# A change to a kernel

A Trainium2 kernel in Tile. Each change is traced through the code before it is run; then its result is given, and at the end why.

## The inputs

The reference program's inputs, by name, type and shape:

~~~text
L0_attn_x: float32 [4, 2048, 512]
L0_attn_ln_g: float32 [512]
L0_attn_ln_b: float32 [512]
L0_attn_W_qkv: float32 [512, 1536]
L0_attn_b_qkv: float32 [1536]
L0_attn_W_gate: float32 [512, 512]
L0_attn_b_gate: float32 [512]
L0_attn_W_proj: float32 [512, 512]
L0_attn_b_proj: float32 [512]
L0_ffn_U1: float32 [512, 128]
L0_ffn_V1: float32 [128, 2048]
L0_ffn_b1: float32 [2048]
L0_ffn_U2: float32 [2048, 128]
L0_ffn_V2: float32 [128, 512]
L0_ffn_b2: float32 [512]
~~~

## The kernel

This version passes the check below.

~~~python
from contextlib import ExitStack
import concourse.bass as bass
import concourse.tile as tile
from concourse import mybir
from concourse._compat import with_exitstack
from concourse.masks import make_identity, make_upper_triangular
F32 = mybir.dt.float32
I32 = mybir.dt.int32
AF = mybir.ActivationFunctionType
ALU = mybir.AluOpType
AX = mybir.AxisListType
P = 128
EPS = 1e-5
@with_exitstack
def tile_linear_attention_block(
    ctx: ExitStack,
    tc: tile.TileContext,
    x: bass.AP,
    ln_g: bass.AP,
    ln_b: bass.AP,
    w_qkv: bass.AP,
    b_qkv: bass.AP,
    w_gate: bass.AP,
    b_gate: bass.AP,
    w_proj: bass.AP,
    b_proj: bass.AP,
    u1: bass.AP,
    v1: bass.AP,
    b1: bass.AP,
    u2: bass.AP,
    v2: bass.AP,
    b2: bass.AP,
    out: bass.AP,
):
    nc = tc.nc
    B, T, D = x.shape
    DH = 32
    H = D // DH
    NK = D // P
    HG = P // DH
    FF = v1.shape[1]
    NF = FF // P
    R = u1.shape[1]
    NJ = 4
    BT = NJ * P
    NC = B * T // P
    NBLK = NC // NJ
    SEQ = T // P
    assert D == 512 and R == P and T % BT == 0
    xf = x.flatten_outer_dims()
    of = out.flatten_outer_dims()
    const = ctx.enter_context(tc.tile_pool(name="const", bufs=1))
    xp = ctx.enter_context(tc.tile_pool(name="xp", bufs=17))
    work = ctx.enter_context(tc.tile_pool(name="work", bufs=1))
    psum = ctx.enter_context(tc.tile_pool(name="psum", bufs=1, space=bass.MemoryType.PSUM))
    dram = ctx.enter_context(tc.tile_pool(name="dram", bufs=1, space=bass.MemoryType.DRAM))
    def bank(name):
        return psum.tile([P, 512], F32, tag="bank", bufs=6, name=name)
    x_of = {}
    def load_x(c):
        t = xp.tile([P, D], F32, tag="x", name=f"x_{c}")
        nc.sync.dma_start(t, xf[bass.ts(c, P), :])
        x_of[c] = t
    def columns(src, n, name, queue):
        t = const.tile([P, n], F32, tag=name, name=name)
        queue.dma_start(t, src.rearrange("(k p) -> p k", p=P))
        return t
    def weights(src, name, cols=1):
        k, n = src.shape[0] // P, src.shape[1]
        t = const.tile([P, k, n], F32, tag=name, name=name)
        step = max(1, k // 4)
        pieces = []
        for m in range(cols):
            at = slice(m * n // cols, (m + 1) * n // cols)
            for c in range(0, k, step):
                pieces.append(
                    lambda c=c, at=at: nc.sync.dma_start(
                        t[:, c : c + step, at],
                        src[c * P : (c + step) * P, at].rearrange("(k p) n -> p k n", p=P),
                    )
                )
        return t, pieces
    def load(pieces):
        for piece in pieces:
            piece()
    def row(src, tag, bufs, name, queue):
        t = work.tile([1, D], F32, tag=tag, bufs=bufs, name=name)
        queue.dma_start(t, src.unsqueeze(0))
        return t
    load_x(0)
    bg_one = row(b_gate, "a", 4, "bg_one", nc.scalar)
    bp_one = row(b_proj, "oT", 1, "bp_one", nc.scalar)
    b2_one = row(b2, "pT", 1, "b2_one", nc.scalar)
    b_col = columns(ln_b, NK, "b_col", nc.scalar)
    g_col = columns(ln_g, NK, "g_col", nc.scalar)
    wg, pieces = weights(w_gate, "wg")
    load(pieces)
    for c in range(1, NJ):
        load_x(c)
    wqkv, pieces = weights(w_qkv, "wqkv", cols=3)
    load(pieces[:NK])
    bqkv_one = [row(b_qkv[bass.ts(n, D)], "a", 4, f"bqkv_one_{n}", nc.sync) for n in range(3)]
    load(pieces[NK:])
    load_x(NJ)
    wp, pieces = weights(w_proj, "wp")
    load(pieces)
    load_x(NJ + 1)
    b1_col = columns(b1, NF, "b1_col", nc.sync)
    u1_sb, pieces = weights(u1, "u1_sb")
    load(pieces)
    v1_sb, pieces = weights(v1, "v1_sb")
    load(pieces)
    u2_sb, pieces = weights(u2, "u2_sb")
    load(pieces)
    v2_sb, pieces = weights(v2, "v2_sb")
    load(pieces)
    ident = const.tile([P, P], F32, tag="ident", name="ident")
    make_identity(nc, ident)
    causal = const.tile([P, P], F32, tag="causal", name="causal")
    make_upper_triangular(nc, causal, val=1.0, diag=True)
    own_head = const.tile([P, P], F32, tag="own_head", name="own_head")
    nc.gpsimd.memset(own_head, 0.0)
    for r in range(HG):
        nc.gpsimd.memset(own_head[r * DH : (r + 1) * DH, r * DH : (r + 1) * DH], 1.0)
    keep = const.tile([P, NK, P + 1], F32, tag="keep", name="keep")
    nc.gpsimd.memset(keep, 1.0)
    nc.gpsimd.memset(keep[:, :, 0:1], 0.0)
    eps_col = const.tile([P, 1], F32, tag="eps_col", name="eps_col")
    nc.gpsimd.memset(eps_col, EPS)
    first_root = const.tile([P, 1], F32, tag="first_root", name="first_root")
    nc.scalar.activation(first_root, eps_col, AF.Sqrt)
    def new_moments(name):
        return work.tile([P, NJ, nc.vector.BN_AGGR_DIM], F32, tag="mv", bufs=5, name=name)
    def moments(src, mv, j):
        st = work.tile([P, nc.vector.BN_STATS_DIM], F32, tag="st", bufs=3, name="st")
        nc.vector.bn_stats(st, src)
        nc.vector.bn_aggr(mv[:, j, :], st)
    def inverse_deviation(var, tag, name):
        n = var.shape[-1]
        sd = work.tile([P, NJ], F32, tag="sd", bufs=2, name=f"sd_{name}")
        nc.scalar.activation(sd[:, 0:n], var, AF.Sqrt, bias=eps_col)
        rs = work.tile([P, NJ], F32, tag=tag, bufs=5, name=f"{tag}_{name}")
        nc.vector.reciprocal(rs[:, 0:n], sd[:, 0:n])
        return rs[:, 0:n]
    def inverse_deviation_by_steps(var, tag, name):
        n = var.shape[-1]
        v = work.tile([P, NJ], F32, tag="newton_v", name=f"newton_v_{name}")[:, 0:n]
        nc.gpsimd.tensor_scalar_add(v, var, EPS)
        rs = work.tile([P, NJ], F32, tag=tag, bufs=5, name=f"{tag}_{name}")[:, 0:n]
        nc.gpsimd.tensor_scalar(
            rs.bitcast(I32), v.bitcast(I32), -0.5, float(0x5F3759DF), ALU.mult, ALU.add
        )
        t = work.tile([P, NJ], F32, tag="newton_t", name=f"newton_t_{name}")[:, 0:n]
        for _ in range(3):
            nc.gpsimd.tensor_mul(t, rs, rs)
            nc.gpsimd.tensor_mul(t, t, v)
            nc.gpsimd.tensor_scalar(t, t, -0.5, 1.5, ALU.mult, ALU.add)
            nc.gpsimd.tensor_mul(rs, rs, t)
        return rs
    def normalizer(mean, rs, name, engine):
        n = rs.shape[-1]
        shift = work.tile([P, NJ], F32, tag="shift", bufs=6, name=f"shift_{name}")[:, 0:n]
        engine.tensor_mul(shift, mean, rs)
        engine.tensor_scalar_mul(shift, shift, -1.0)
        return rs, shift
    def normalized(src, norm, j, name):
        t = work.tile([P, D], F32, tag="xn", bufs=2, name=name)
        rs, shift = norm
        nc.scalar.activation(
            t, src, AF.Identity, scale=rs[:, j : j + 1], bias=shift[:, j : j + 1]
        )
        return t
    def features_first(src, name):
        ps = bank(name)
        for k in range(NK):
            nc.tensor.transpose(ps[:, bass.ts(k, P)], src[:, bass.ts(k, P)], ident)
        return ps.rearrange("p (g t) -> p g t", t=P)
    NQ = P // DH
    def blocks(src, name):
        st = work.tile([P, NQ, NK, DH], F32, tag="blocks", bufs=3, name=f"blocks_{name}")
        nc.vector.transpose(
            st.rearrange("p j k t -> p k j t"), src.rearrange("p (k j m) -> p k j m", k=NK, m=DH)
        )
        return st
    back = []
    def transfers_back():
        while back:
            back.pop(0)()
    def turned_in_quarters(src, to, name):
        st = blocks(src, name)
        dr = dram.tile([P, NQ, P], F32, tag="dr", bufs=6, name=f"dr_{name}")
        nc.sync.dma_start(dr, st.rearrange("p j k t -> p j (k t)"))
        transfers_back()
        def read():
            for i in range(NQ):
                nc.sync.dma_start(
                    to[:, i].rearrange("p k t -> p (k t)"),
                    dr[i * DH : (i + 1) * DH].rearrange("m j f -> j m f"),
                )
        back.append(read)
    def turned(src, to, name):
        st = blocks(src, name)
        dr = dram.tile([DH, NQ, NK, NQ, DH], F32, tag="drn", bufs=2, name=f"drn_{name}")
        for i in range(NQ):
            nc.sync.dma_start(
                dr[:, :, :, i, :].rearrange("m j k t -> m (j k) t"),
                st[i * DH : (i + 1) * DH].rearrange("m j k t -> m (j k) t"),
            )
        transfers_back()
        back.append(
            lambda: nc.sync.dma_start(
                to.rearrange("p k t -> p (k t)"), dr.rearrange("m j k i t -> j m (k i t)")
            )
        )
    first_norm = {}
    def first_norm_factors(chunks, mv):
        at = slice(chunks[0] % NJ, chunks[-1] % NJ + 1)
        name = str(chunks[0])
        inverse, engine = inverse_deviation_by_steps, nc.gpsimd
        if chunks[0] < NJ:
            inverse, engine = inverse_deviation, nc.vector
        rs = inverse(mv[:, at, 1], "rs_o", name)
        norm = normalizer(mv[:, at, 0], rs, f"o{name}", engine)
        inner = work.tile([P, NJ], F32, tag="inner", bufs=2, name=f"inner_{name}")
        inner = inner[:, 0 : len(chunks)]
        engine.tensor_mul(inner, mv[:, at, 1], rs)
        engine.tensor_mul(inner, inner, rs)
        scale = inverse(inner, "scale", name)
        for n, c in enumerate(chunks):
            first_norm[c] = norm, n, scale[:, n : n + 1]
    xlT_of = {}
    def normalize_chunk(c):
        norm, n, _ = first_norm[c]
        xl = normalized(x_of[c], norm, n, f"xl_{c}")
        t = work.tile([P, NK, P], F32, tag="xlT", bufs=NJ, name=f"xlT_{c}")
        xlT_of[c] = t
        if c < NJ:
            nc.scalar.copy(t, features_first(xl, f"ps_xl_{c}"))
        else:
            turned(xl, t, f"xl_{c}")
    def project(c, w, col, name):
        ps = bank(name)
        for k in range(NK):
            nc.tensor.matmul(
                ps,
                xlT_of[c][:, k, :],
                w[:, k, col : col + D],
                start=(k == 0),
                stop=(k == NK - 1),
            )
        return ps
    def temp(name):
        return work.tile([P, D], F32, tag="tmp", bufs=2, name=name)
    def gate_of(c):
        ps = project(c, wg, 0, f"ps_g_{c}")
        gate = work.tile([P, D], F32, tag="gate", bufs=NJ, name=f"gate_{c}")
        nc.vector.tensor_add(gate, ps, bg_row)
        return gate
    def sigmoid_of(c, gate):
        total = work.tile([P, 1], F32, tag="total", bufs=NJ, name=f"total_{c}")
        nc.scalar.activation(gate, gate, AF.Sigmoid, accum_out=total)
        rg = work.tile([P, 1], F32, tag="rg", bufs=NJ, name=f"rg_{c}")
        return total, rg
    def gate_factor(total, rg):
        nc.vector.tensor_scalar(rg, total, 1.0 / D, EPS, ALU.mult, ALU.add)
        nc.vector.reciprocal(rg, rg)
    def squares_of(c, n, gate, rg):
        ps = project(c, wqkv, n * D, f"ps_qk_{c}_{n}")
        t = temp(f"qk_{c}_{n}")
        nc.vector.scalar_tensor_tensor(
            t, ps, first_norm[c][2], bqkv_row[:, n * D : (n + 1) * D], ALU.mult, ALU.add
        )
        nc.vector.scalar_tensor_tensor(t, t, 0.0, gate, ALU.max, ALU.mult)
        sq = work.tile([P, D], F32, tag="qk"[n], bufs=2, name=f"{'qk'[n]}_{c}")
        nc.scalar.activation(sq, t, AF.Square, scale=rg)
        if n == 0:
            nc.scalar.activation(sq, sq, AF.Identity, bias=eps_col)
        return sq
    def values_of(c):
        scale = first_norm[c][2]
        ps = project(c, wqkv, 2 * D, f"ps_v_{c}")
        v = work.tile([P, D], F32, tag="v", bufs=2, name=f"v_{c}")
        nc.vector.scalar_tensor_tensor(
            v, ps, scale, bqkv_row[:, 2 * D : 3 * D], ALU.mult, ALU.add
        )
        return v
    state = {"S": None, "sums": None, "bank": None}
    def turn_queries(c, q):
        qT = work.tile([P, NQ, NK, DH], F32, tag="qT", bufs=2, name=f"qT_{c}")
        turned_in_quarters(q, qT, f"q_{c}")
        return qT
    def turn_keys(c, k):
        t = work.tile([P, NQ, NK, DH], F32, tag="kq", name=f"kq_{c}")
        turned_in_quarters(k, t, f"k_{c}")
        nc.gpsimd.tensor_scalar_add(k, k, EPS)
        return t
    def sums_of(c, kq, qT):
        kT = work.tile([P, NK, P + 1], F32, tag="kT", bufs=2, name=f"kT_{c}")
        if c % SEQ == 0:
            nc.gpsimd.memset(kT[:, :, 0:1], 0.0)
        else:
            nc.gpsimd.tensor_copy(kT[:, :, 0:1], state["sums"][:, :, P : P + 1])
        nc.scalar.activation(
            kT[:, :, 1 : P + 1].rearrange("p k (i t) -> p k i t", t=DH),
            kq.rearrange("p i k t -> p k i t"),
            AF.Identity,
            bias=eps_col,
        )
        sums = work.tile([P, NK, P + 1], F32, tag="sums", bufs=2, name=f"sums_{c}")
        flat = "p g t -> p (g t)"
        nc.vector.tensor_tensor_scan(
            sums.rearrange(flat),
            keep.rearrange(flat),
            kT.rearrange(flat),
            0.0,
            ALU.mult,
            ALU.add,
        )
        state["sums"] = sums
        qs = work.tile([P, NK, P], F32, tag="qsum", name=f"qsum_{c}")
        nc.gpsimd.tensor_mul(
            qs.rearrange("p k (i t) -> p k i t", t=DH),
            qT.rearrange("p i k t -> p k i t"),
            sums[:, :, 1 : P + 1].rearrange("p k (i t) -> p k i t", t=DH),
        )
        return kT, qs
    def scores_of(c, qT, kT):
        ps = [bank(f"ps_a_{c}_{r}") for r in range(HG)]
        for g in range(NK):
            for r in range(HG):
                rows = slice(r * DH, (r + 1) * DH)
                nc.tensor.matmul(
                    ps[r][:, bass.ts(g, P)],
                    kT[rows, g, 1 : P + 1],
                    qT[rows, :, g, :],
                    start=True,
                    stop=True,
                )
        scores = []
        for r in range(HG):
            a = work.tile([P, NK, P], F32, tag="a", bufs=4, name=f"a_{c}_{r}")
            nc.vector.tensor_tensor(
                a,
                ps[r].rearrange("p (g t) -> p g t", t=P),
                causal.unsqueeze(1).to_broadcast([P, NK, P]),
                ALU.mult,
            )
            scores.append(a)
        return scores
    def inverse_denominators(c, qs):
        back = work.tile([P, H, DH], F32, tag="back", name=f"back_{c}")
        nc.vector.transpose(back.rearrange("p n d -> p (n d)"), qs.rearrange("p g t -> p (g t)"))
        den = work.tile([P, H], F32, tag="den", bufs=2, name=f"den_{c}")
        nc.vector.reduce_sum(den, back, axis=AX.X)
        nc.vector.tensor_scalar_add(den, den, EPS)
        nc.vector.reciprocal(den, den)
        inv = work.tile([P, NK, P], F32, tag="inv", bufs=2, name=f"inv_{c}")
        nc.vector.transpose(
            inv.rearrange("p g t -> p (g t)"), den.unsqueeze(2).to_broadcast([P, H, DH])
        )
        return inv
    def weighted(c, scores, qT, k, v, inv):
        S = state["S"]
        first = c % SEQ == 0
        num = bank(f"ps_n_{c}")
        if not first:
            for g in range(NK):
                nc.tensor.matmul(
                    num[:, bass.ts(g, P)],
                    S[:, g, :],
                    qT[:, :, g, :],
                    start=(g == 0),
                    stop=False,
                    skip_group_check=True,
                )
        for g in range(NK):
            for r in range(HG):
                h = g * HG + r
                nc.tensor.matmul(
                    num[r * DH : (r + 1) * DH, bass.ts(g, P)],
                    v[:, h * DH : (h + 1) * DH],
                    scores[r][:, g, :],
                    start=first and g == 0,
                    stop=True,
                    skip_group_check=True,
                )
        oT = work.tile([P, NK, P], F32, tag="oT", name=f"oT_{c}")
        nc.vector.tensor_tensor(oT, num.rearrange("p (g t) -> p g t", t=P), inv, ALU.mult)
        if c % SEQ != SEQ - 1:
            if first:
                state["bank"] = psum.tile([P, 512], F32, tag="S", name=f"ps_S_{c}")
            for g in range(NK):
                nc.tensor.matmul(
                    state["bank"][:, bass.ts(g, P)],
                    k[:, bass.ts(g, P)],
                    v[:, bass.ts(g, P)],
                    start=first and g == 0,
                    stop=True,
                    skip_group_check=True,
                )
            new = work.tile([P, NK, P], F32, tag="S", bufs=2, name=f"S_{c}")
            nc.vector.tensor_tensor(
                new,
                state["bank"].rearrange("p (g e) -> p g e", e=P),
                own_head.unsqueeze(1).to_broadcast([P, NK, P]),
                ALU.mult,
            )
            state["S"] = new
        return oT
    def project_out(c, oT, mv):
        ps = bank(f"ps_p_{c}")
        for g in range(NK):
            nc.tensor.matmul(ps, oT[:, g, :], wp[:, g, :], start=(g == 0), stop=(g == NK - 1))
        xt = x_of[c]
        nc.vector.tensor_add(xt, ps, xt)
        moments(xt, mv, c % NJ)
    x2T_of = {}
    def second_norm(b, chunks, mv):
        at = slice(chunks[0] % NJ, chunks[-1] % NJ + 1)
        name = str(chunks[0])
        rs = inverse_deviation_by_steps(mv[:, at, 1], "rs_f", name)
        norm = normalizer(mv[:, at, 0], rs, f"f{name}", nc.gpsimd)
        def normalize(n, c):
            if b not in x2T_of:
                x2T_of[b] = work.tile([P, NJ, NQ, NK, DH], F32, tag="x2T", name=f"x2T_{b}")
            xt = x_of[c]
            x2 = normalized(xt, norm, n, f"x2_{c}")
            nc.gpsimd.tensor_add(xt, xt, b2_row)
            to = x2T_of[b][:, c % NJ]
            def turn():
                if c == NC - 1:
                    nc.scalar.copy(
                        to.rearrange("p i k t -> p k i t"),
                        features_first(x2, f"ps_x2_{c}").rearrange("p k (i t) -> p k i t", t=DH),
                    )
                else:
                    turned_in_quarters(x2, to, f"x2_{c}")
            return turn
        return [lambda n=n, c=c: normalize(n, c) for n, c in enumerate(chunks)]
    def feed_forward(b):
        x2T = x2T_of.pop(b)
        held = {"h": {}}
        def down():
            ps = bank(f"ps_P_{b}")
            for k in range(NK):
                nc.tensor.matmul(
                    ps,
                    u1_sb[:, k, :],
                    x2T[:, :, :, k, :].rearrange("p j i t -> p (j i) t"),
                    start=(k == 0),
                    stop=(k == NK - 1),
                )
            held["p"] = work.tile([P, BT], F32, tag="pT", name=f"pT_{b}")
            nc.vector.tensor_copy(held["p"], ps)
            held["q"] = psum.tile([P, BT], F32, tag="acc", name=f"ps_Q_{b}")
        def hidden(f):
            ps = bank(f"ps_h_{b}_{f}")
            nc.tensor.matmul(ps, v1_sb[:, 0, bass.ts(f, P)], held["p"], start=True, stop=True)
            h = work.tile([P, BT], F32, tag="h", bufs=3, name=f"h_{b}_{f}")
            nc.scalar.activation(h, ps, AF.Gelu_apprx_tanh, bias=b1_col[:, f : f + 1])
            held["h"][f] = h
        def gather(f):
            nc.tensor.matmul(
                held["q"], u2_sb[:, f, :], held["h"].pop(f), start=(f == 0), stop=(f == NF - 1)
            )
        def both(f):
            if f < NF:
                hidden(f)
            if f >= 2:
                gather(f - 2)
            if f == NF + 1:
                held["qs"] = work.tile([P, BT], F32, tag="qs", name=f"qs_{b}")
                nc.vector.tensor_copy(held["qs"], held["q"])
        def up(j):
            c = b * NJ + j
            ps = bank(f"ps_u_{c}")
            nc.tensor.matmul(ps, held["qs"][:, bass.ts(j, P)], v2_sb[:, 0, :], start=True, stop=True)
            xt = x_of.pop(c)
            nc.vector.tensor_add(xt, ps, xt)
            nc.sync.dma_start(of[bass.ts(c, P), :], xt)
        return (
            [down]
            + [lambda f=f: both(f) for f in range(NF + 2)]
            + [lambda j=j: up(j) for j in range(NJ)]
        )
    rest = []
    def pump(n):
        for _ in range(min(n, len(rest))):
            rest.pop(0)()
    ones = keep[:, 0, 1 : P + 1]
    bg_row = const.tile([P, D], F32, tag="bg_row", name="bg_row")
    bqkv_row = const.tile([P, 3 * D], F32, tag="bqkv_row", name="bqkv_row")
    bp_row = const.tile([P, D], F32, tag="bp_row", name="bp_row")
    b2_row = const.tile([P, D], F32, tag="b2_row", name="b2_row")
    def spread(to, one, name):
        ps = bank(name)
        nc.tensor.matmul(ps, ones[0:1, :], one, start=True, stop=True)
        nc.scalar.copy(to, ps)
    offsets = {}
    def offset_terms(n):
        cols = slice(n * D, (n + 1) * D)
        t = offsets[n] = temp(f"offset_{n}")
        nc.vector.tensor_scalar_mul(t, wqkv[:, 0, cols], b_col[:, 0:1])
        for k in range(1, NK):
            nc.vector.scalar_tensor_tensor(
                t, wqkv[:, k, cols], b_col[:, k : k + 1], t, ALU.mult, ALU.add
            )
        nc.vector.tensor_add(t[0:1, :], t[0:1, :], bqkv_one[n])
    def gain_in_weights(n, k):
        cols = slice(n * D, (n + 1) * D)
        nc.scalar.activation(wqkv[:, k, cols], wqkv[:, k, cols], AF.Copy, scale=g_col[:, k : k + 1])
    def offset_sum(n):
        cols = slice(n * D, (n + 1) * D)
        ps = bank(f"ps_b_{n}")
        nc.tensor.matmul(ps, ones, offsets.pop(n), start=True, stop=True)
        nc.scalar.copy(bqkv_row[:, cols], ps)
    ctx.enter_context(tc.manual_schedule())
    mv = new_moments("mv_0")
    gates = {}
    moments(x_of[0], mv, 0)
    first_norm_factors([0], mv)
    spread(bg_row, bg_one, "ps_bg")
    normalize_chunk(0)
    for c in range(1, NJ):
        moments(x_of[c], mv, c)
    first_norm_factors(range(1, NJ), mv)
    normalize_chunk(1)
    spread(bp_row, bp_one, "ps_bp")
    spread(b2_row, b2_one, "ps_b2")
    gates[0] = [gate_of(0)]
    normalize_chunk(2)
    offset_terms(0)
    gates[1] = [gate_of(1)]
    normalize_chunk(3)
    for k in range(NK):
        gain_in_weights(0, k)
    gates[2] = [gate_of(2)]
    for c in range(3):
        gates[c] += sigmoid_of(c, gates[c][0])
        gate_factor(*gates[c][1:])
    offset_terms(1)
    gates[3] = [gate_of(3)]
    offset_sum(0)
    offset_terms(2)
    for k in range(NK):
        gain_in_weights(1, k)
    gates[3] += sigmoid_of(3, gates[3][0])
    gate_factor(*gates[3][1:])
    mv_first = mv_second = None
    ready = None
    waiting = []
    def spare():
        return waiting.pop(0)() if waiting else (lambda: None)
    for c in range(NC + 1):
        b, j = divmod(c, NJ)
        e = c - 1
        live = c < NC
        turn = lambda: None
        if live:
            if NJ <= c + 1 < NC:
                normalize_chunk(c + 1)
            if c not in gates:
                gates[c] = [gate_of(c)]
                gates[c] += sigmoid_of(c, gates[c][0])
        if ready is not None:
            q_, k_, v_, qT, kT, qs = ready
            nc.gpsimd.tensor_add(x_of[e], x_of[e], bp_row)
        if live:
            gate, total, rg = gates.pop(c)
            if c >= NJ:
                gate_factor(total, rg)
            turn = spare()
            q = squares_of(c, 0, gate, rg)
            turn()
            q_turned = turn_queries(c, q)
            if c == 0:
                offset_sum(1)
                offset_sum(2)
                for g in range(NK):
                    gain_in_weights(2, g)
            k = squares_of(c, 1, gate, rg)
        if ready is not None:
            scores = scores_of(e, qT, kT)
            inv = inverse_denominators(e, qs)
        if live:
            kq = turn_keys(c, k)
            spare()()
            transfers_back()
            pump(1)
            v = values_of(c)
            if c == 0:
                mv_first = new_moments("mv_1")
                moments(x_of[NJ], mv_first, 0)
            n = c + NJ + 1
            if n < NC:
                if n % NJ == 0:
                    mv_first = new_moments(f"mv_{n // NJ}")
                moments(x_of[n], mv_first, n % NJ)
                if n % NJ == NJ - 1:
                    first_norm_factors(range(n + 1 - NJ, n + 1), mv_first)
            if c + 6 < NC:
                load_x(c + 6)
        else:
            pump(3)
            spare()()
            transfers_back()
        if ready is not None:
            if e % NJ == 0:
                mv_second = new_moments(f"mv2_{e // NJ}")
            oT = weighted(e, scores, qT, k_, v_, inv)
            if not live:
                pump(1)
            project_out(e, oT, mv_second)
            if e // NJ == NBLK - 1:
                waiting += second_norm(NBLK - 1, [e], mv_second)
            elif j == 0:
                waiting += second_norm(b - 1, range(c - NJ, c), mv_second)
            if not live:
                pump(4)
                turn = spare()
                pump(2)
                turn()
        pump(3)
        if live:
            kT, qs = sums_of(c, kq, q_turned)
            ready = q, k, v, q_turned, kT, qs
        if j == 2 and c > NJ:
            rest += feed_forward(b - 1)
            pump(3)
        else:
            pump((1, 2, 3, 1)[j])
    rest += feed_forward(NBLK - 1)
    pump(len(rest))
_INS = [
    "L0_attn_x",
    "L0_attn_ln_g",
    "L0_attn_ln_b",
    "L0_attn_W_qkv",
    "L0_attn_b_qkv",
    "L0_attn_W_gate",
    "L0_attn_b_gate",
    "L0_attn_W_proj",
    "L0_attn_b_proj",
    "L0_ffn_U1",
    "L0_ffn_V1",
    "L0_ffn_b1",
    "L0_ffn_U2",
    "L0_ffn_V2",
    "L0_ffn_b2",
]
_OUTS = [((4, 2048, 512), "float32")]
def kernel(**inputs):
    import numpy as _np
    import concourse.bacc as _bacc
    import concourse.tile as _tile
    from concourse import mybir as _mybir
    from concourse.bass_utils import run_bass_kernel_spmd as _run
    nc = _bacc.Bacc("TRN2", target_bir_lowering=False, num_devices=1)
    arrays, args = {}, []
    for name in _INS:
        a = _np.ascontiguousarray(inputs[name])
        arrays[f"in_{name}_dram"] = a
        args.append(
            nc.dram_tensor(
                f"in_{name}_dram", a.shape, _mybir.dt.from_np(a.dtype), kind="ExternalInput"
            ).ap()
        )
    for i, (shape, dtype) in enumerate(_OUTS):
        dt = _mybir.dt.from_np(_np.dtype(dtype))
        args.append(nc.dram_tensor(f"out_{i}_dram", shape, dt, kind="ExternalOutput").ap())
    with _tile.TileContext(nc) as tc:
        tile_linear_attention_block(tc, *args)
    r = _run(nc, [arrays], core_ids=[0])
    got = tuple(r.results[0][f"out_{i}_dram"] for i in range(len(_OUTS)))
    return got[0]
~~~

## The check

Each version is built for the chip and then run in the instruction-level simulator with its race detector on. The run must end, and the outputs must be finite and agree with the reference within bounds. A version can fail by a data race, a semaphore race, a deadlock, NaN or inf, wrong values, a read of memory that it has not written, or a refusal by the build. The simulator fills memory that was never written with NaN and refuses most reads of bytes that still belong to an earlier tile. Tile gives a tile its slot at its first write; tiles of one tag take their slots in the order in which the code first writes them, while other ready work may be reordered; a deadlock over slots is found when the kernel is built. The race detector takes semaphore waits and drains, with what follows from them, as order. Queue order serves between TensorE's matmuls and transposes, except in the row-tile case below; on another engine it does not order a compute instruction's write after an earlier compute instruction's read, whatever the distance. It also counts as data races, when nothing orders them, two engines on one PSUM bank and 32-partition quadrant, reads included; two matmuls from different row tiles of one tiling mode into one bank and quadrant; and two Pool instructions in which different Q7 cores both read or both write the same 16 partitions, the cores being counted from each operand's start partition. A wait on an engine's compute instruction covers its earlier compute instructions. Most reads of SBUF or PSUM bytes last written under another tensor's name are refused, padding included.

## Change 1, to the kernel above

~~~diff
--- before.py
+++ after.py
@@ -280,10 +280,11 @@
         scale = first_norm[c][2]
         ps = project(c, wqkv, 2 * D, f"ps_v_{c}")
         v = work.tile([P, D], F32, tag="v", bufs=2, name=f"v_{c}")
-        nc.vector.scalar_tensor_tensor(
-            v, ps, scale, bqkv_row[:, 2 * D : 3 * D], ALU.mult, ALU.add
-        )
-        return v
+        def evict():
+            nc.vector.scalar_tensor_tensor(
+                v, ps, scale, bqkv_row[:, 2 * D : 3 * D], ALU.mult, ALU.add
+            )
+        return v, evict
     state = {"S": None, "sums": None, "bank": None}
     def turn_queries(c, q):
         qT = work.tile([P, NQ, NK, DH], F32, tag="qT", bufs=2, name=f"qT_{c}")
@@ -497,9 +498,9 @@
         nc.tensor.matmul(ps, ones[0:1, :], one, start=True, stop=True)
         nc.scalar.copy(to, ps)
     offsets = {}
-    def offset_terms(n):
+    def offset_terms(n, tag, bufs):
         cols = slice(n * D, (n + 1) * D)
-        t = offsets[n] = temp(f"offset_{n}")
+        t = offsets[n] = work.tile([P, D], F32, tag=tag, bufs=bufs, name=f"offset_{n}")
         nc.vector.tensor_scalar_mul(t, wqkv[:, 0, cols], b_col[:, 0:1])
         for k in range(1, NK):
             nc.vector.scalar_tensor_tensor(
@@ -520,84 +521,93 @@
     moments(x_of[0], mv, 0)
     first_norm_factors([0], mv)
     spread(bg_row, bg_one, "ps_bg")
+    spread(bp_row, bp_one, "ps_bp")
     normalize_chunk(0)
     for c in range(1, NJ):
         moments(x_of[c], mv, c)
     first_norm_factors(range(1, NJ), mv)
+    gates[0] = [gate_of(0)]
     normalize_chunk(1)
-    spread(bp_row, bp_one, "ps_bp")
-    spread(b2_row, b2_one, "ps_b2")
-    gates[0] = [gate_of(0)]
+    offset_terms(0, "inv", 2)
+    gates[1] = [gate_of(1)]
     normalize_chunk(2)
-    offset_terms(0)
-    gates[1] = [gate_of(1)]
+    for k in range(NK):
+        gain_in_weights(0, k)
+    for c in range(2):
+        gates[c] += sigmoid_of(c, gates[c][0])
+        gate_factor(*gates[c][1:])
+    offset_terms(1, "inv", 2)
     normalize_chunk(3)
     for k in range(NK):
-        gain_in_weights(0, k)
-    gates[2] = [gate_of(2)]
-    for c in range(3):
-        gates[c] += sigmoid_of(c, gates[c][0])
-        gate_factor(*gates[c][1:])
-    offset_terms(1)
-    gates[3] = [gate_of(3)]
+        gain_in_weights(1, k)
     offset_sum(0)
-    offset_terms(2)
-    for k in range(NK):
-        gain_in_weights(1, k)
-    gates[3] += sigmoid_of(3, gates[3][0])
-    gate_factor(*gates[3][1:])
     mv_first = mv_second = None
     ready = None
     waiting = []
+    EARLY = NJ + 3
     def spare():
         return waiting.pop(0)() if waiting else (lambda: None)
+    def gate_in_step(c):
+        if c < NC and c not in gates:
+            gates[c] = [gate_of(c)]
+            gates[c] += sigmoid_of(c, gates[c][0])
+    def first_moments(n):
+        nonlocal mv_first
+        if n >= NC:
+            return
+        if n % NJ == 0:
+            mv_first = new_moments(f"mv_{n // NJ}")
+        moments(x_of[n], mv_first, n % NJ)
+        if n % NJ == NJ - 1:
+            first_norm_factors(range(n + 1 - NJ, n + 1), mv_first)
     for c in range(NC + 1):
         b, j = divmod(c, NJ)
         e = c - 1
         live = c < NC
-        turn = lambda: None
+        early = c < EARLY
         if live:
             if NJ <= c + 1 < NC:
                 normalize_chunk(c + 1)
-            if c not in gates:
-                gates[c] = [gate_of(c)]
-                gates[c] += sigmoid_of(c, gates[c][0])
+            gate_in_step(c)
         if ready is not None:
             q_, k_, v_, qT, kT, qs = ready
             nc.gpsimd.tensor_add(x_of[e], x_of[e], bp_row)
+            if not early:
+                inv = inverse_denominators(e, qs)
         if live:
             gate, total, rg = gates.pop(c)
-            if c >= NJ:
+            if c > 1:
                 gate_factor(total, rg)
             turn = spare()
             q = squares_of(c, 0, gate, rg)
             turn()
+            if ready is not None and early:
+                inv = inverse_denominators(e, qs)
+            if not early or c == 2:
+                first_moments(c + NJ + 1)
             q_turned = turn_queries(c, q)
             if c == 0:
                 offset_sum(1)
-                offset_sum(2)
                 for g in range(NK):
                     gain_in_weights(2, g)
+                offset_terms(2, "back", 1)
             k = squares_of(c, 1, gate, rg)
+            if c == 0:
+                gate_in_step(2)
         if ready is not None:
             scores = scores_of(e, qT, kT)
-            inv = inverse_denominators(e, qs)
+            if c == 1:
+                gate_in_step(3)
         if live:
             kq = turn_keys(c, k)
-            spare()()
+            if c == NC - 1:
+                spare()()
             transfers_back()
             pump(1)
-            v = values_of(c)
+            v, evict_values = values_of(c)
             if c == 0:
-                mv_first = new_moments("mv_1")
-                moments(x_of[NJ], mv_first, 0)
-            n = c + NJ + 1
-            if n < NC:
-                if n % NJ == 0:
-                    mv_first = new_moments(f"mv_{n // NJ}")
-                moments(x_of[n], mv_first, n % NJ)
-                if n % NJ == NJ - 1:
-                    first_norm_factors(range(n + 1 - NJ, n + 1), mv_first)
+                offset_sum(2)
+                spread(b2_row, b2_one, "ps_b2")
             if c + 6 < NC:
                 load_x(c + 6)
         else:
@@ -605,16 +615,19 @@
             spare()()
             transfers_back()
         if ready is not None:
+            oT = weighted(e, scores, qT, k_, v_, inv)
+        if live:
+            evict_values()
+        if ready is not None:
             if e % NJ == 0:
                 mv_second = new_moments(f"mv2_{e // NJ}")
-            oT = weighted(e, scores, qT, k_, v_, inv)
             if not live:
                 pump(1)
             project_out(e, oT, mv_second)
-            if e // NJ == NBLK - 1:
+            if e >= NC - 2:
                 waiting += second_norm(NBLK - 1, [e], mv_second)
-            elif j == 0:
-                waiting += second_norm(b - 1, range(c - NJ, c), mv_second)
+            elif e % 2 == 1:
+                waiting += second_norm(e // NJ, [e - 1, e], mv_second)
             if not live:
                 pump(4)
                 turn = spare()
@@ -622,6 +635,11 @@
                 turn()
         pump(3)
         if live:
+            if early and c != 2:
+                if c == 0:
+                    first_moments(NJ)
+                else:
+                    first_moments(c + NJ + 1)
             kT, qs = sums_of(c, kq, q_turned)
             ready = q, k, v, q_turned, kT, qs
         if j == 2 and c > NJ:
~~~

### Trace

1. The diff, hunk by hunk.
 - `values_of` returns `v` and a closure `evict`: tag "v" (2 slots), one bank of tag "bank".
 - `offset_terms` takes a tag and a slot count instead of "tmp".
 - Prelude: `spread(bp_row…)` moves up, `spread(b2_row…)` leaves; offsets 0 and 1 use "inv", and gates 2 and 3 leave.
 - New `EARLY = 7`, `gate_in_step`, `first_moments` (tag "mv", 5 slots).
 - Loop: `inverse_denominators` moves (tags "back", "den", "inv"); `gate_factor` runs for `c > 1`; offset 2 uses "back"; gates 2 and 3 are made in steps 0 and 1; the second `spare()()` is for the last chunk only.
 - `weighted` precedes the eviction of `v`; `second_norm` gets pairs; the first moments move.

2. Deferred `v`. Does a reader come before the writer? `ready` carries v_c to `weighted` in step c+1, while `evict_values()` runs in step c. Slot: v_2 takes the slot of v_0, whose last readers are the matmuls of `weighted(0)` in step 1. v_1 is evicted after `weighted(0)` but in the other slot. The bank ps_v_c stays held across `weighted`, which opens ps_n_e, and a pump may have opened one more. `project_out` opens ps_p_e only after `evict_values()`. Six slots cover this, so no cycle forms.

3. "inv" and "back" as homes for offsets. offset_0 and offset_1 take the two "inv" slots; they are read by `offset_sum(0)` in the prelude and `offset_sum(1)` in step 0. inv_0 is first written in step 1, after both. offset_2 takes "back" and is read by `offset_sum(2)` in step 0; back_0 comes in step 1. Each is [P, 512] F32, 2048 bytes per partition, as the tags already hold. No space grows.

4. Row tiles. bp_one shares "oT" and is read in the prelude; oT_0 is written in step 1. b2_one shares "pT" and is read at the end of step 0; pT_0 appears in step 6. bqkv_one[2] shares "a" and is read by `offset_terms(2, "back", 1)` in step 0, before a_0_0 in step 1. `b2_row` is first read by a `normalize` in step 3. All written in time.

5. Order of gain and offset. Are offsets taken from unscaled weights? For n = 0 and 1, `offset_terms` precedes `gain_in_weights`. In step 0 for n = 2, `gain_in_weights(2, g)` comes first and `offset_terms(2, "back", 1)` second. Dependencies follow the written order, so offset 2 sums b·g·W where the previous version summed b·W. That differs unless g is 1 or b is 0. The inputs are not printed, so this is a possible wrong value, not a certain one.

6. Gates. Step 0 uses `gates[0]`, already with total and rg, factor done; step 1 likewise. `gate_in_step(2)` runs in step 0 and `gate_in_step(3)` in step 1; `gate_factor` runs in steps 2 and 3 because `c > 1`. Their xlT_2 and xlT_3 come from the prelude. xlT_4 (step 3) reuses the slot of xlT_0, last read in step 0. This closes.

7. `second_norm` by pairs. e = 1 (step 2) queues chunks 0 and 1; steps 3 and 4 pop them. e = 3 (step 4) queues 2 and 3, popped in steps 5 and 6. `feed_forward(0)` at the end of step 6 then pops a full x2T_0, and its `pump(3)` issues `down`. Chunk 4, queued in step 6, first writes x2T_1 in step 7, after `down` was issued. At the end e = 61 queues 60 and 61 in step 62; step 63 pops both through `turn` and the extra `spare()()`; e = 62 is queued in step 63 and popped in step 64, e = 63 after that. NC = 64, so all four chunks of the last block are there before the final `feed_forward`.

8. First moments, chunk by chunk. Which call gives each chunk its statistics? The prelude covers 0 to 3. Step 0: `early` is true and c is not 2, so the upper call is skipped; the lower one takes `if c == 0: first_moments(NJ)`, n = 4, making mv_1 and writing row 0. The `else` is not taken, so n = 0 + 4 + 1 = 5 is not called. Step 1: the lower call is `first_moments(c + NJ + 1)`, n = 6, row 2. Step 2: the upper call, n = 7, row 3. Step 3: n = 8, a new mv_2. Step 7: the upper call, n = 12.

9. Is chunk 5 reached anywhere else? The removed block did `moments(x_of[NJ], mv_first, 0)` and then, in the same step 0, n = 5. In the new code step 0 makes one call, and no other value of c gives c + 5 = 5. `project_out` writes only the mv2 tiles. So `mv_1[:, 1, :]` has no writer.

10. Its reader. In step 2 `first_moments(7)` has 7 % 4 = 3 and calls `first_norm_factors(range(4, 8), mv_first)`, where `at` is slice(0, 4). `inverse_deviation_by_steps(mv[:, at, 1], …)` starts with `nc.gpsimd.tensor_scalar_add(v, var, EPS)`, which reads all four rows. Row 1 of mv_1 is unwritten. The "mv" tag has 5 slots: mv_0 took one and mv_1 is the second tile, so its slot holds no earlier tile and the bytes are the simulator's fill. Nothing conditions this read; it happens on every schedule, in step 2.

11. Later blocks: steps 3, 4, 5, 6 give n = 8, 9, 10, 11, so mv_2 is complete, and from step 7 on n = c + 5 without gaps. Only chunk 5 is missing.

12. Weighing. The offset order of step 5 would show only in final values, and depends on inputs. The unread-chunk fault of steps 8 to 10 is certain and met earlier, as a GpSimd read of a never-written row of mv_1; NaN further on would be only its consequence. The forecast is a read of unwritten memory.

Verdict before the run: it reads memory that it has not written, or goes out of bounds (chance of passing: 3 in 100).

### Result

The version read memory that it had not written, or went out of bounds.

~~~text
RuntimeError: Attempt to read data for sbuf tensor mv_1_373 (id: 85) accessed memory that's partially uninitialized
~~~

## Trying a fix

Steps 8 to 10 found this fault: `mv_1_373` in the message is likely the tile `mv_1`, and "partially uninitialized" fits row 1, that of chunk 5. A repair must write it before `first_norm_factors(range(4, 8), …)`. Step 5's late `offset_terms(2, "back", 1)` is mended too.

~~~diff
--- before.py
+++ after.py
@@ -589,7 +589,7 @@
             if c == 0:
                 offset_sum(1)
+                offset_terms(2, "back", 1)
                 for g in range(NK):
                     gain_in_weights(2, g)
-                offset_terms(2, "back", 1)
             k = squares_of(c, 1, gate, rg)
             if c == 0:
@@ -639,6 +639,5 @@
                 if c == 0:
                     first_moments(NJ)
-                else:
-                    first_moments(c + NJ + 1)
+                first_moments(c + NJ + 1)
             kT, qs = sums_of(c, kq, q_turned)
             ready = q, k, v, q_turned, kT, qs
~~~

Step 0 now gives chunks 4 and 5 their moments, so all four rows of `mv_1` are written before step 2 reads them; `x_5` is loaded in the prelude. `offset_terms(2, "back", 1)` again sums over weights without the gain. No tag or slot is added, and "back" is free until step 1. What remains is a fault that the early stop hid, such as a race in the moved pieces; the traced slots speak against one. Chance of passing: 88 in 100.

The patched version passed the check.

The run confirms that the missing row is gone and that nothing else fails the check; the patched version was not run on a chip. The second hunk cures the fault, since chunk 5 gets its own statistics. No run tested the first hunk, the order of offset and gain, alone. The change keeps its other moves; step 0 merely makes two calls again. Step 1 could make n = 5 before n = 6 instead; that was not run.

## Why change 1 failed

The rule that a version can fail by a read of never-written memory comes from the check. Before the change the removed block made both calls, n = 4 and n = 5, in step 0.

On a chip (not run) the code would normalize chunk 5 by whatever SBUF held, so its values would be wrong.

The second rule is in the code: a sum over unscaled weights must precede their scaling in place. The prelude's `offset_terms(2)` kept it.

The trace in hindsight. Steps 8 to 10 decided it, and they hold; the passing run settles the missing row. It leaves step 5 open as a run, since the failing run ended on the refused read and the patched version mends both faults at once. The code supports step 5: `gain_in_weights` writes its scaled columns back into `wqkv`, which `offset_terms` then reads. No step rested on left-out lines; step 5 marked its dependence on unprinted inputs.

To carry over. When a change moves per-chunk work into conditional calls at several places of a software-pipelined loop, list the chunk index each step produces through the prelude and first steps, and check that every row the block-wide read covers has a writer. Where weights are scaled in place, check also that each sum over the unscaled weights still comes first.
